# A change to a kernel

A Trainium2 kernel in raw Bass. Each change is traced through the code before it is run; then its result is given, and at the end why.

## The inputs

From the reference program:

~~~python
kernel_name = 'mk_conv_attn_hybrid_d2_conv_nchw128_r4_6133c3'
~~~

The reference program's inputs, by name, type and shape:

~~~text
x: float32 [16, 32, 56, 56]
L0_conv_w2: float32 [32, 32, 1, 3]
L0_conv_p6w: float32 [1, 32, 7, 1]
L0_conv_w7: float32 [32, 1, 1, 5]
L0_conv_w8: float32 [32, 1, 5, 5]
L0_conv_p9w: float32 [1, 1, 7, 32]
L1_attn_Wq: float32 [32, 32]
L1_attn_bq: float32 [32]
L1_attn_Wk: float32 [32, 32]
L1_attn_bk: float32 [32]
L1_attn_Wv: float32 [32, 32]
L1_attn_bv: float32 [32]
L1_ffn_router_w: float32 [32, 8]
L1_ffn_router_b: float32 [8]
L1_ffn_expert_w: float32 [8, 32, 32]
L1_ffn_expert_b: float32 [8, 32]
~~~

## The kernel

This version passes the check below. Parts that the changes do not touch are left out, as marked.

~~~python
import math
from contextlib import ExitStack
from typing import NamedTuple
import numpy as np
import concourse.bass as bass
from concourse import mybir
F32 = mybir.dt.float32
F16 = mybir.dt.float16
ALU = mybir.AluOpType
ACT = mybir.ActivationFunctionType
AX = mybir.AxisListType
N, C, H, W = 16, 32, 56, 56
# ... lines 13 to 17 left out
NT = T // TILE
# ... lines 19 to 118 left out
def prepare(nc, x, wts, scr):
    with ExitStack() as ctx:
# ... lines 121 to 180 left out
        psT = ps("psT", [P, 2, 512])
        psG = ps("psG", [P, 512])
        psQ = ps("psQ", [P, 3, 512])
        names = ("w_in w_zero w_dve w_pe x_in xi_used t2_zero xp_ready stat_var stat_std conv3_full conv5_full "
                 "q_full t2_ready t_full t_free gram_done lhs10_ready x1_ready tok_out tk_in tm_cen tm_sq tm_var "
                 "tm_std taps_done gram_out gram_sum xh_ready y_high res_ready res_out val_ready val_out y16_ready k_full ks_ready ks_out u_hi "
                 "u_ready us_out order")
        (w_in, w_zero, w_dve, w_pe, x_in, xi_used, t2_zero, xp_ready, stat_var, stat_std, conv3_full, conv5_full,
         q_full, t2_ready, t_full, t_free, gram_done, lhs10_ready, x1_ready, tok_out, tk_in, tm_cen, tm_sq,
# ... lines 190 to 199 left out
        TSETS = G * NT + NT
# ... lines 201 to 213 left out
        def yrows(ap, row, col, rows=TR):
            a = row * YW + col
            return ap[..., a:a + rows * YW].rearrange("p (r w) -> p r w", w=YW)[:, :, 0:W]
        @block.sync
        def _(sp):
            def load(g):
                sp.dma_start(XI, x_g[bass.ds(g, 1)].rearrange("a p t -> (a p) t")).then_inc(x_in, 16)
            load(0)
            for dst, name in ((ident, "ident"), (ident16, "ident16"), (eye4, "eye4"), (w8s, "w8s"), (w8e, "w8e"),
                              (w7e, "w7e")):
                sp.dma_start(dst[:], wts[name]).then_inc(w_in, 16)
            sp.dma_start(p6[:], wts["p6"]).then_inc(w_in, 16)
            sp.dma_start(p9[:].rearrange("p a c -> p (a c)"), wts["p9"]).then_inc(w_in, 16)
            sp.wait_ge(w_zero, 1)
            sp.dma_start(lhs2[0:C, 0, :], wts["w2t"][0]).then_inc(w_in, 16)
            sp.dma_start(lhs2[C:2 * C, 0, :], wts["w2t"][2]).then_inc(w_in, 16)
            sp.dma_start(lhs2[0:C, 1, :], wts["w2t"][1]).then_inc(w_in, 16)
            sp.dma_start(wqk[1:C, :, :], wts["wqk"][1:C, :].rearrange("p (a c) -> p a c", a=2)).then_inc(w_in, 16)
            sp.dma_start(wqk[0:1, :, :], wts["bqk"].rearrange("p (a c) -> p a c", a=2)).then_inc(w_in, 16)
            sp.dma_start(wqk0[1:C, :, :], wts["wqk"][0:1, :].broadcast_to([C - 1, 2 * C]).rearrange(
                "p (a c) -> p a c", a=2)).then_inc(w_in, 16)
            def fill_stacks(g, h):
                a, z = (0, XS_CUT) if h == 0 else (XS_CUT, XS_LEN)
                for n, s in STRIP_ORDER:
                    sp.dma_start(XS[C * s:C * s + C, n, a:z],
                                 Xp[C * n:C * n + C, 2 * s + a:2 * s + z]).then_inc(xs_in[h], 16)
            def fill_stacks2(g, h):
                a, z = (0, YS_CUT) if h == 0 else (YS_CUT, YS_LEN)
                sp.wait_ge(t2_ready, g * NT + (3 if h == 0 else NT))
                for n, s in STRIP_ORDER:
                    sp.dma_start(T2S[C * s:C * s + C, n, a:z],
                                 T2[C * n:C * n + C, YW * s + a:YW * s + z]).then_inc(t2s_in[h], 16)
            def store_keys(m, n, z):
                r = m * G + n
                sp.wait_ge(ks_ready, (r + 1) * KSETS)
                sp.dma_start(image("ks", r), z.KS).then_inc(ks_out, 16)
            def store_queries(m, n, z):
                r = m * G + n
                sp.wait_ge(u_ready, (r + 1) * QSETS)
                sp.dma_start(image("us", r), z.US).then_inc(us_out, 16)
            def store_stacks(m, n, z):
                store_keys(m, n, z)
                store_queries(m, n, z)
            def step(g, new, old, more):
                m = g - 1
                if old and not new:
                    for n in range(G):
                        store_stacks(m, n, own[n])
                    return
                if old:
                    sp.wait_ge(conv5_full, g * NT)
                    fill_stacks(g, 1)
                    fill_stacks2(g, 0)
                    store_stacks(m, 0, first[0])
                    sp.wait_ge(tok_out, m * 16 + 16)
                else:
                    sp.wait_ge(xp_ready, 1)
                    fill_stacks(0, 0)
                    fill_stacks(0, 1)
                    fill_stacks2(0, 0)
                fill_stacks2(g, 1)
                if old:
                    store_keys(m, 1, first[1])
                if more:
                    sp.wait_ge(gram_done, (g + 1) * 2 * G)
                    load(g + 1)
                if old:
                    store_queries(m, 1, first[1])
                    store_stacks(m, 2, first[2])
                if more:
                    sp.wait_ge(xp_ready, g + 2)
                    sp.wait_ge(conv5_full, g * NT + 4)
                    fill_stacks(g + 1, 0)
                if old:
                    store_stacks(m, 3, first[3])
            steps(step)
            for done in (res_out, val_out, ks_out, us_out):
                sp.wait_ge(done, N * 16)
        @block.tensor
        def _(pe):
# ... lines 294 to 299 stand in the diff
                    for n in range(G):
                        last = nc.tensor.matmul(psA[C * n:C * n + C, i % 2, 0:TILE], lhs2[:, j, :],
                                                xrows(XS[:, n], XTOP + TR * i, XLEFT - 1 + j),
                                                start=(j == 0), stop=(j == 1))
                last.then_inc(conv3_full, 1)
            def turn_stack(g, n, h):
                for k in HALVES[h]:
# ... lines 307 to 312 stand in the diff
                    last.then_inc(t_full, 1)
            def correlate(g, n, h):
                place = (h * G + n) % 2
                pe.wait_ge(t_free, g * TSETS + turned_set(n, h, HALVES[h][-1]) + 1)
                for i in range(G * len(HALVES[h])):
                    q = i % G
                    last = nc.tensor.matmul(psG[C * q:C * q + C, n * P:(n + 1) * P], TT[0:GR, place, i, 0:C],
                                            TT[0:GR, place, i, :], start=(h == 0 and n == 0 and i < G),
                                            stop=(h == 1 and n == G - 1 and i >= G * (len(HALVES[h]) - 1)))
                    if i == G * len(HALVES[h]) - 1:
                        last.then_inc(gram_done, 1)
            def conv5(g, i, taps=range(7), beside=()):
                if i >= 2 and taps[0] == 0:
                    pe.wait_ge(x1_ready, g * NT + i - 1)
                for j in taps:
                    if j == 5 and i in (0, 2):
                        pe.wait_ge(t2s_in[i // 2], (g + 1) * STRIPS)
                    for n in range(G):
                        o = psA[C * n:C * n + C, (NT + i) % 2, 0:TILE]
                        if j < 5:
                            w, v = lhs8[:, j, :], xrows(XS[:, n], TR * i + 2 * j, 2)
                        else:
                            w, v = lhs10[:, j - 5, n, :], yrows(T2S[:, n], TR * i + YTOP * (6 - j), YLEFT)
                        last = nc.tensor.matmul(o, w, v, start=(j == 0), stop=(j == 6))
                    if j == 6:
                        last.then_inc(conv5_full, 1)
                    if j - taps[0] < len(beside):
                        part, *args = beside[j - taps[0]]
                        part(*args)
            def mix(g):
                for i in range(2):
                    pe.wait_ge(gram_out, g * 2 + i + 1)
                    nc.tensor.matmul(psT[:, i], adder[:], (gsb, gT)[i][:], start=True, stop=True).then_inc(gram_sum, 1)
            def turn_output(g):
                pe.wait_ge(x1_ready, g * NT + NT)
                for k in range(NT):
                    u = G * NT + k
                    pe.wait_ge(t_free, g * TSETS + u - 1)
                    for q in range(min(G, NC - G * k)):
                        a = (G * k + q) * P
                        last = nc.tensor.transpose(psT[:, u % 2, q * P:(q + 1) * P], X1[:, a:a + P], ident[:])
                    last.then_inc(t_full, 1)
            def turn_keys(m, n, s, z):
                r = m * G + n
                if s == 0:
                    pe.wait_ge(y16_ready, r + 1)
                if r >= 1:
                    pe.wait_ge(u_ready, r * QSETS - 2 + s)
                o = psQ[:, s % 3].bitcast(F16)
                for q in range(min(8, JC - 8 * s)):
                    j = 8 * s + q
                    last = nc.tensor.transpose(o[:, q * P:(q + 1) * P], z.Y16[:, j * P:(j + 1) * P], ident16[:])
                last.then_inc(k_full, 1)
            def queries(m, n, i, z):
                r = m * G + n
                if i == 0:
                    pe.wait_ge(ks_ready, (r + 1) * KSETS)
                    if r >= 1:
                        pe.wait_ge(u_ready, r * QSETS)
                elif i == 3:
                    pe.wait_ge(u_ready, r * QSETS + 1)
                o, k = psQ[:, (KSETS + i) % 3, 0:QTILE], z.KS[:, i * QTILE:(i + 1) * QTILE]
                nc.tensor.matmul(o, mhi[:], k, start=True, stop=False)
                nc.tensor.matmul(o, mlo[:], k, start=False, stop=True).then_inc(q_full, 1)
            def step(g, new, old, more):
                m = g - 1
                def keys_of(n):
                    return [(turn_keys, m, n, s, first[n]) for s in range(KSETS)] if old else []
                def queries_of(n):
                    return [(queries, m, n, i, first[n]) for i in range(QSETS)] if old else []
                def run(parts):
                    for part, *args in parts:
                        part(*args)
                if not new:
                    for n in range(G):
                        for s in range(KSETS):
                            turn_keys(m, n, s, own[n])
# ... lines 390 to 397 stand in the diff
                turn_stack(g, 2, 0)
                correlate(g, 1, 0)
                turn_stack(g, 3, 0)
                correlate(g, 2, 0)
                run(keys_of(0))
                correlate(g, 3, 0)
                for i in range(3, NT):
                    conv3(g, i)
                    run(queries_of(0)[i - 3:i - 2])
                turn_stack(g, 0, 1)
                turn_stack(g, 1, 1)
                correlate(g, 0, 1)
                turn_stack(g, 2, 1)
                correlate(g, 1, 1)
                run(keys_of(1))
                turn_stack(g, 3, 1)
                correlate(g, 2, 1)
                run(queries_of(1)[0:2])
                correlate(g, 3, 1)
                run(queries_of(1)[2:4])
                pe.wait_ge(t2_ready, g * NT + NT)
                conv5(g, 0, range(0, 2))
                mix(g)
                conv5(g, 0, range(2, 5))
                conv5(g, 1, range(0, 5))
                pe.wait_ge(lhs10_ready, g + 1)
                for i in range(2):
                    conv5(g, i, range(5, 7))
                between = {2: keys_of(2), 3: queries_of(2)}
                for i in range(2, NT - 1):
# ... lines 428 to 434 stand in the diff
            pe.wait_ge(w_dve, 2)
            steps(step)
        @block.scalar
        def _(act):
            def to_t2(g, i):
                if i == 0:
                    act.wait_ge(t2_zero, 1)
                    if g > 0:
                        act.wait_ge(taps_done, g)
                        for h in range(2):
                            act.wait_ge(t2s_in[h], g * STRIPS)
                act.wait_ge(conv3_full, g * NT + i + 1)
                nc.scalar.activation(yrows(T2[:], YTOP + TR * i, YLEFT),
                                     psA[:, i % 2, 0:TILE].rearrange("p (r w) -> p r w", w=W),
                                     ACT.Copy).then_inc(t2_ready, 1)
            def turned(g, n, h, part=slice(None)):
                place = (h * G + n) % 2
                if h * G + n >= 2:
                    act.wait_ge(gram_done, g * 2 * G + h * G + n - 1)
                else:
                    act.wait_ge(xi_used, g + 1)
                for k in HALVES[h][part]:
                    u = turned_set(n, h, k)
                    a = G * (k - HALVES[h][0])
                    act.wait_ge(t_full, g * TSETS + u + 1)
                    nc.scalar.activation(TT[0:GR, place, a:a + G, :], psT[0:GR, u % 2].rearrange("p (q s) -> p q s", q=G),
                                         ACT.Copy).then_inc(t_free, 1)
            def squares(m, n, z):
                if n >= 1 and z is first[n]:
                    act.wait_ge(ks_out, m * G * 16 + n * 16)
                act.wait_ge(tm_cen, m * G + n + 1)
                nc.scalar.activation(z.SQ, z.XH, ACT.Square).then_inc(tm_sq, 1)
            def deviations(m, n):
                act.wait_ge(tm_var, m * G + n + 1)
                nc.scalar.activation(lrs[:], lvar[:], ACT.Sqrt).then_inc(tm_std, 1)
            def high_parts(m, n, z):
                r = m * G + n
                if r >= 1 and z is first[n]:
                    act.wait_ge(k_full, r * KSETS)
                act.wait_ge(xh_ready, r + 1)
                nc.scalar.activation(z.Y[:, :, :, 0, :], z.XR, ACT.Copy).then_inc(y_high, 1)
            def keys(m, n, z):
                for s in range(KSETS):
                    a = 8 * s * P
                    w = min(8 * P, TQ - a)
                    act.wait_ge(k_full, (m * G + n) * KSETS + s + 1)
                    nc.scalar.activation(z.KS[:, a:a + w], psQ[:, s % 3].bitcast(F16)[:, 0:w], ACT.Copy).then_inc(ks_ready, 1)
            def query_high(m, n, tiles, z):
                if n >= 1 and z is first[n]:
                    act.wait_ge(us_out, m * G * 16 + n * 16)
                for i in tiles:
                    act.wait_ge(q_full, (m * G + n) * QSETS + i + 1)
                    nc.scalar.activation(z.US[:, i * QTILE:(i + 1) * QTILE], psQ[:, (KSETS + i) % 3, 0:QTILE],
                                         ACT.Copy).then_inc(u_hi, 1)
            def step(g, new, old, more):
                m = g - 1
                if old and not new:
                    def images(part, *ns):
                        for n in ns:
                            part(m, n, own[n])
                    def root(n):
                        deviations(m, n)
                    def queries_high(n):
                        query_high(m, n, range(QSETS), own[n])
                    images(squares, 0, 1)
                    root(0)
                    images(high_parts, 0)
                    images(squares, 2)
                    root(1)
                    images(keys, 0)
                    images(high_parts, 1)
                    images(squares, 3)
                    root(2)
                    queries_high(0)
                    images(high_parts, 2)
                    images(keys, 1)
                    root(3)
                    queries_high(1)
                    images(high_parts, 3)
                    images(keys, 2)
                    queries_high(2)
                    images(keys, 3)
                    queries_high(3)
                    return
                if old:
# ... lines 520 to 527 stand in the diff
                if old:
                    deviations(m, 0)
                turned(g, 1, 0)
                if old:
                    high_parts(m, 0, first[0])
                turned(g, 2, 0)
                turned(g, 3, 0)
                if old:
                    keys(m, 0, first[0])
                for i in range(3, NT):
                    to_t2(g, i)
                    if old:
                        query_high(m, 0, (i - 3,), first[0])
                turned(g, 0, 1, slice(0, 2))
                if old:
                    squares(m, 1, first[1])
                turned(g, 0, 1, slice(2, None))
                turned(g, 1, 1, slice(0, 2))
                if old:
                    deviations(m, 1)
                turned(g, 1, 1, slice(2, None))
                if old:
                    high_parts(m, 1, first[1])
                turned(g, 2, 1)
                if old:
                    keys(m, 1, first[1])
                turned(g, 3, 1)
                if old:
                    query_high(m, 1, range(QSETS), first[1])
                    squares(m, 2, first[2])
                    deviations(m, 2)
                    high_parts(m, 2, first[2])
                if more:
                    act.wait_ge(stat_var, g + 2)
                    nc.scalar.activation(rs[:], var[:], ACT.Sqrt).then_inc(stat_std, 1)
                if old:
                    keys(m, 2, first[2])
                    query_high(m, 2, range(QSETS), first[2])
                    squares(m, 3, first[3])
# ... lines 567 to 573 stand in the diff
                    u = G * NT + k
                    q = min(G, NC - G * k)
                    act.wait_ge(t_full, g * TSETS + u + 1)
                    v = psT[:, u % 2, 0:q * P].rearrange("p (q n c) -> p n q c", n=G, c=C)
                    nc.scalar.activation(TK[:, :, G * k:G * k + q, :], v[:, 0:2], ACT.Copy)
                    nc.scalar.activation(TM[:, :, G * k:G * k + q, :], v[:, 2:G], ACT.Copy).then_inc(t_free, 1)
                if old:
                    act.wait_ge(ks_out, m * G * 16 + G * 16)
                    act.wait_ge(us_out, m * G * 16 + G * 16)
            act.wait_ge(stat_var, 1)
            nc.scalar.activation(rs[:], var[:], ACT.Sqrt).then_inc(stat_std, 1)
            steps(step)
        @block.gpsimd
        def _(pool):
            def store_tokens(m, n, z, more):
                r = m * G + n
                pool.wait_ge(res_ready, r + 1)
                pool.dma_start(image("res", r), z.TK.rearrange("p k c -> p (k c)")).then_inc(res_out, 16)
                pool.wait_ge(val_ready, r + 1)
                pool.dma_start(image("val", r), z.XH.rearrange("p k c -> p (k c)")).then_inc(val_out, 16)
                if n < 2 and more:
                    if n == 0:
                        pool.wait_ge(tok_out, m * 16 + 16)
                    pool.wait_ge(res_out, m * G * 16 + (n + 1) * 16)
                    pool.dma_start(TK[:, n].rearrange("p k c -> p (k c)"), image("tokens", r + 2)).then_inc(tk_in, 16)
            def step(g, new, old, more):
                if old:
                    for n in range(G):
                        pool.wait_ge(xh_ready, (g - 1) * G + n + 1)
                        z = first[n] if new else own[n]
                        nc.gpsimd.tensor_tensor(z.TK, z.TK, z.XH, ALU.add).then_inc(res_ready, 1)
                        store_tokens(g - 1, n, z, new)
            steps(step)
        @block.vector
        def _(dve):
            added = [0]
            done = [0]
            base = [0]
            def mark(ins):
                done[0] += 1
                return ins.then_inc(order, 1)
            def settled():
                dve.wait_ge(order, base[0] + done[0])
            def link(ins):
                mark(ins)
                settled()
            nc.vector.memset(lhs2[:], 0.0)
            nc.vector.memset(wqk[:], 0.0)
            nc.vector.memset(wqk0[:], 0.0).then_inc(w_zero, 1)
            nc.vector.memset(Xp[:], 0.0)
            nc.vector.memset(T2[:], 0.0).then_inc(t2_zero, 1)
            nc.vector.memset(X1[:, T:NC * P], 0.0)
            nc.vector.memset(lhs10[:], 0.0).then_inc(w_zero, 1)
            dve.wait_ge(w_zero, 2)
            dve.wait_ge(w_in, 16 * NW)
            for s in range(G):
                nc.vector.tensor_copy(adder[:, C * s:C * s + C], eye4[:])
            for i in range(5):
                nc.vector.tensor_scalar(lhs8[:, i, :], eye4[:], w8s[:, i:i + 1], None, ALU.mult)
            nc.vector.tensor_scalar(w7d[:], eye4[0:C], w7e[0:C, 2:3], None, ALU.mult)
            for i in range(2):
                link(nc.vector.tensor_scalar(p69[:, i, :], p9[:, i, :], p6[:, i:i + 1],
                                             -1.0 / math.sqrt(H * W * C * 7), ALU.mult, ALU.mult))
            link(nc.vector.tensor_tensor(wqk[:], wqk[:], wqk0[:], ALU.subtract))
            for i in range(2):
                link(nc.vector.transpose(wqkT[:, i, :], wqk[:, i, :]))
            for i in range(2):
                for s in range(G):
                    last = nc.vector.tensor_copy(wqkT4[:, i, s, :], wqkT[:, i, :])
            last.then_inc(w_dve, 1)
            dve.wait_ge(w_pe, 1)
            link(nc.vector.tensor_scalar(mfull[:], psG[:, 0:P], 1.0 / math.sqrt(C), None, ALU.mult))
            link(nc.vector.tensor_copy(mhi[:], mfull[:]))
            link(nc.vector.tensor_tensor(mlo[:], mfull[:], mhi[:], ALU.subtract))
            for w in (mhi, mlo):
                for h in range(2):
                    for q in range(2):
                        a = (2 * q + 1 - h) * C
                        link(nc.vector.memset(w[P // 2 * h:P // 2 * h + P // 2, a:a + C], 0.0))
                    link(nc.vector.memset(w[P // 2 * h + C:P // 2 * h + C + 1, :], 0.0))
# ... lines 654 to 679 left out
            def centre(m, n, z):
                lsum = lsums[n % 2]
                if n < 2 or z is not first[n]:
                    dve.wait_ge(t_free, m * TSETS + TSETS)
# ... lines 684 to 712 left out
            def taps_row(rows):
                dve.wait_ge(x1_ready, added[0])
# ... lines 715 to 739 left out
            def step(g, new, old, more):
# ... lines 741 to 744 left out
                def add(tiles):
                    for i in tiles:
                        dve.wait_ge(conv5_full, g * NT + i + 1)
                        v = X1[:, i * TILE:(i + 1) * TILE]
                        nc.vector.tensor_tensor(v, psA[:, (NT + i) % 2, 0:TILE], v, ALU.add).then_inc(x1_ready, 1)
# ... lines 750 to 771 left out
                if new:
                    dve.wait_ge(xp_ready, g + 1)
                    if old:
                        dve.wait_ge(t_full, g * TSETS)
# ... lines 776 to 808 left out
                if more:
# ... lines 810 to 814 left out
                if more:
                    statistics(g + 1, range(4, NT))
                add((1,))
                if more:
# ... lines 819 to 837 left out
                if more:
# ... lines 839 to 1268 left out
def finish(nc, scr, out, fin):
    with ExitStack() as ctx:
# ... lines 1271 to 1346 left out
        def _(pe):
# ... lines 1348 to 1398 left out
            def step(n, c, r):
# ... lines 1400 to 1403 left out
                more = n + 1 < N
                def ahead(chunks):
                    if more:
# ... lines 1407 to 1651 left out
~~~

## The check

Each version is built for the chip and then run in the instruction-level simulator with its race detector on. The run must end, and the outputs must be finite and agree with the reference within bounds. A version can fail by a data race, a semaphore race, a deadlock, NaN or inf, wrong values, a read of memory that it has not written, or a refusal by the build. The simulator fills memory that was never written with NaN and refuses most reads of bytes that still belong to an earlier tile.

## Change 1, to the kernel above

~~~diff
--- before.py
+++ after.py
@@ -294,6 +294,8 @@
             def conv3(g, i):
                 if i in (0, 3):
                     pe.wait_ge(xs_in[i // 3], (g + 1) * STRIPS)
+                if i < 2 and g > 0:
+                    pe.wait_ge(x1_ready, g * NT - 1 + i)
                 if i >= 2:
                     pe.wait_ge(t2_ready, g * NT + i - 1)
                 for j in range(2):
@@ -307,6 +309,8 @@
                     u = turned_set(n, h, k)
                     if u >= 2:
                         pe.wait_ge(t_free, g * TSETS + u - 1)
+                    elif g > 0:
+                        pe.wait_ge(t_free, g * TSETS)
                     for q in range(G):
                         a = (XTOP + 2 * (G * k + q)) * XW
                         last = nc.tensor.transpose(psT[0:GR, u % 2, q * P:(q + 1) * P], XS[:, n, a:a + GR], ident[:])
@@ -390,8 +394,9 @@
                         for i in range(QSETS):
                             queries(m, n, i, own[n])
                     return
-                for i in range(3):
-                    conv3(g, i)
+                if not old:
+                    for i in range(3):
+                        conv3(g, i)
                 turn_stack(g, 0, 0)
                 turn_stack(g, 1, 0)
                 correlate(g, 0, 0)
@@ -428,7 +433,12 @@
                     conv5(g, i, beside=between.get(i, ()))
                 conv5(g, NT - 1, range(0, 4))
                 conv5(g, NT - 1, range(4, 7), keys_of(3))
+                if more:
+                    conv3(g + 1, 0)
                 run(queries_of(3))
+                if more:
+                    conv3(g + 1, 1)
+                    conv3(g + 1, 2)
                 turn_output(g)
             pe.wait_ge(w_dve, 1)
             nc.tensor.matmul(psG[:, 0:P], wqkT4[:, 0], wqkT4[:, 1], start=True, stop=True).then_inc(w_pe, 1)
@@ -520,8 +530,9 @@
                     act.wait_ge(t_free, g * TSETS)
                     act.dma_start(tok_g[bass.ds(m, 1), :, 2:G].rearrange("a p n f -> (a p) n f"),
                                   TM.rearrange("p n k c -> p n (k c)")).then_inc(tok_out, 16)
-                for i in range(3):
-                    to_t2(g, i)
+                if not old:
+                    for i in range(3):
+                        to_t2(g, i)
                 if old:
                     squares(m, 0, first[0])
                 turned(g, 0, 0)
@@ -567,7 +578,14 @@
                     deviations(m, 3)
                     high_parts(m, 3, first[3])
                     keys(m, 3, first[3])
+                if more:
+                    to_t2(g + 1, 0)
+                if old:
                     query_high(m, 3, range(QSETS), first[3])
+                if more:
+                    to_t2(g + 1, 1)
+                    to_t2(g + 1, 2)
+                if old:
                     act.wait_ge(res_out, m * G * 16 + G * 16)
                 act.wait_ge(conv5_full, g * NT + NT)
                 for k in range(NT):
~~~

### Trace

1. The diff, in order.
 - PE `conv3`: new wait on `x1_ready` of `g*NT - 1 + i` for i = 0, 1 and g > 0 (psA banks 0, 1).
 - PE `turn_stack`: new wait `t_free >= g*TSETS` for sets u = 0, 1 (psT banks 0, 1).
 - PE `step`: the first three `conv3` stay only when `not old`.
 - PE tail: `conv3(g+1, 0)` before `queries_of(3)`; `conv3(g+1, 1)` and `conv3(g+1, 2)` before `turn_output`.
 - ACT head: `to_t2` 0..2 only when `not old`.
 - ACT tail: `to_t2(g+1, 0)` before `query_high(m, 3, ...)`, then `to_t2(g+1, 1)` and `to_t2(g+1, 2)`. They write T2, read psA and increment `t2_ready`.

2. Is each tile done once per group? NT is 7: sizes 56 by 56 with `T // TILE`, and the 3/4 splits agree. Step 0 (old false) does conv3(0, 0..2), then conv3(1, 0..2) at its tail. Step 1 skips 0..2 and begins at `for i in range(3, NT)`. A middle step does the same. The last new step has `more` false, so no conv3 for a group past the end. ACT mirrors this. `conv3_full` and `t2_ready` each gain 7 per group, in order of i.

3. psA bank 0. conv5 uses `(NT + i) % 2`: tile 5 is in bank 0, tile 6 in bank 1. conv3(g+1, 0) writes bank 0. Its last reader is `add` of tile 5, which raises `x1_ready` to g*7+6. The wait with g' = g+1 is g'*7 - 1 = g*7+6, an exact match. For g = 0 the value is 6.

4. psA bank 1. conv3(g+1, 1) waits `x1_ready >= g'*7` = g*7+7, which is `add` of tile 6. conv3(g+1, 2) goes back to bank 0 and waits `t2_ready >= g'*7 + 1`, so ACT has read tile 0. conv3(g', 3) in the next step waits g'*7+2. Each wait names the last reader of its bank. PE against DVE in bank 0 and PE against ACT in bank 1 are therefore kept apart, as the PSUM page of the Trainium skill requires for two engines in one bank and quadrant.

5. psT after the move. Before, `turn_stack` sets 0 and 1 of group g were covered because conv3(g, 2) waited for a `t2_ready` that ACT raised after its output copies. That cover is gone: ACT now raises it before those copies. The added `elif g > 0: pe.wait_ge(t_free, g * TSETS)` takes its place. Per group `t_free` gets 28 + 7 = 35 = TSETS, and output sets 33 and 34 sit in banks 1 and 0. Waiting for all 35 covers both banks, and set 2 waits g*35+1 as before.

6. Could psT be hit the other way? `turn_output` begins at u = 28 and waits `t_free >= g*35 + 27`; the new conv3 calls do not use psT. TT writing still follows `xi_used` or `gram_done` and is not moved.

7. XS reads moved earlier. conv3(g+1, 0) waits `xs_in[0] >= (g+2)*STRIPS`, filled by `fill_stacks(g + 1, 0)`. SP issues that after `conv5_full >= g*NT + 4`, as before. Tiles 0..2 use only the half under `xs_in[0]`. The other half is filled only after SP's `conv5_full, g * NT` in the next step, possibly while tiles 0..2 are read; but the earlier placement likewise had no wait on `xs_in[1]` until tile 3.

8. Can SP reach that fill while PE stands at conv3(g+1, 0)? Before it SP needs `t2_ready >= g*NT + NT`, `gram_done`, `us`/`ks` of images 0, 1 and 2, `tok_out`, `xp_ready >= g+2` and conv5 tile 3. Image 2's queries are in `between` on PE, and `query_high(m, 2, ...)` precedes the new ACT work. ACT's `stat_std` for g+1 comes before image 2's keys. `store_stacks(m, 3, ...)` stands after the fill, so image 3 is not needed. Where DVE raises `xp_ready` is left out.

9. T2 overwritten earlier. `to_t2(g+1, 0)` waits `taps_done >= g+1` and both `t2s_in[h] >= (g+1)*STRIPS`. The SP copies of group g's T2 have then landed and the DVE taps are finished. conv5 of group g reads T2S, not T2. T2S is rewritten by `fill_stacks2(g+1, 0)`, behind SP's `conv5_full >= (g+1)*NT`, so raising `t2_ready` early does not free that copy.

10. Deadlock between PE and ACT at the tail? PE: keys of image 3, conv5(6), conv3(g+1, 0), queries 3, conv3 1, conv3 2, outputs. ACT: `keys(m, 3)`, to_t2 0, query_high 3, to_t2 1, 2, then the output copies.
 - conv3 0 needs adds only up to tile 5; to_t2 0 then needs `conv3_full` g'*7+1. Available.
 - Query 3 of image 3 waits `u_ready >= r*QSETS + 1`, which needs DVE's low part after ACT's `u_hi`. ACT is past to_t2 0 and into query_high by then, so it is served.
 - conv3 1 follows the queries; to_t2 1 follows query_high. conv3 2 needs to_t2 0 only.
 - Outputs follow on both sides.
 No cycle between the two.

11. Does DVE join a cycle? It would if DVE did image 3's low parts before `taps_done` of g, or before the add of tile 5: ACT would hold query_high behind to_t2 0. PE issues conv5 tile 5 well before keys 3, and `turn_output` reads X1 on `x1_ready` alone, which suggests that taps contributing to X1 precede the last add. The DVE order itself is in lines left out. The calls placed before and after `queries_of(3)` match an order with tile 5 and the taps early. No printed line shows a cycle. If tile 6's add comes after the low parts, conv3 1 still stands after the queries, which is safe.

12. Step 0 tail: `old` is false, so ACT goes from the Sqrt for `stat_std` straight to to_t2(1, 0), with `taps_done >= 1` and `conv3_full >= 8`. PE does conv3(1, 0) after conv5(0, 6) with `x1_ready >= 6`. ACT has raised `stat_std` already, so Xp for group 1 does not depend on the moved work.

13. Waits lost with the removed blocks. The ACT head keeps `t_free >= g*TSETS` before the TM DMA. The next `to_t2(g', 3)` needs `conv3_full` g'*7+4. SP's `t2_ready >= g*NT + 3` for the strip copies is met earlier, with the same data. All semaphores count up from one engine or are waited for at full DMA totals, so no new ambiguous wait appears. `if g > 0` with a derived index has a counterpart in `r >= 1` over `m * G + n`, and operand shapes are unchanged.

14. Weighing. The riskiest new accesses are conv3(g+1, 0) into bank 0, closed by `x1_ready >= g'*NT - 1`, and the early T2 write, closed by `taps_done` and `t2s_in`. The psT cover that vanished is restored by the new `elif`. What remains is a hang through unprinted DVE order, with no line to support it. The forecast is a pass.

Verdict before the run: it passes the check (chance of passing: 80 in 100).

### Result

The version passed the check. It also gave the right result on a Trainium2 chip.

## Why change 1 passed

A near version failed with a data race:

~~~text
PsumBankConflict: PSUM bank conflict (core 0): PE WRITE(psT) and the earlier Activation READ(psT) both use PSUM bank 2, partitions 0-31, and nothing orders them: the earlier instruction is Activation instruction #54 and engine PE is only synchronized with Activation instructions through #52.
Prior Instruction I-3235 : ACT Activation out=[dt.float32@sb_stacks2_set+2148:[[14176, 128], [800, 2], [1, 32]]] in=[dt.float32@psT_set+64:[[1024, 128], [1, 64]], 0, 1, 0] func=ActivationFunctionType.Copy  update:S[t_free]++1
[cut]
~~~

From that version to this one:

~~~diff
--- before.py
+++ after.py
@@ -308,6 +308,8 @@
                 for k in HALVES[h]:
                     u = turned_set(n, h, k)
-                    if u >= 2 or g > 0:
+                    if u >= 2:
                         pe.wait_ge(t_free, g * TSETS + u - 1)
+                    elif g > 0:
+                        pe.wait_ge(t_free, g * TSETS)
                     for q in range(G):
                         a = (XTOP + 2 * (G * k + q)) * XW
~~~

Moving `conv3` tiles 0 to 2 ahead of `turn_output` removes the old cover of psT. Before, `conv3(g, 2)` waited for a `t2_ready` that ACT raised after its output copies. Now those tiles are finished before the output copies.

A group has 4*7 + 7 = 35 sets in psT. Because 35 is odd, the last output set, u = 34, and the next group's set 0 both use bank `u % 2` = 0. The formula `g * TSETS + u - 1` assumes that the previous user of the bank lies two sets back. Across the group edge it lies one set back. At u = 0 the formula gives 35g - 1, which covers only sets up to 33.

The near version used that formula at `u >= 2 or g > 0`. Its message matches: the unordered reader is Activation #54, 64 elements at psT_set+64 with `t_free` incremented. That is the TM copy of a one-chunk set, likely set 34. PE was synchronized only through #52, likely the TM copy of set 33.

The passing branch `elif g > 0` waits for `g * TSETS`, so set 34 has been read. Set 1 already got 35g from the old formula. That the two sets share a bank comes from the code. That engines must be kept apart per bank and quadrant comes from the PSUM page and the message.

The trace in hindsight. The forecast was right. Step 5 decided it: it names the lost `t2_ready` cover, the 35 sets, sets 33 and 34 in banks 1 and 0, and the `elif` wait for all 35. It did not say that the general formula would fall one short at u = 0, which the near run shows. Recounted values such as g*7+6, g*35+27 and `conv3_full` 8 agree with the code. Steps 8, 9 and 11 rested in part on left-out DVE lines (`xp_ready`, `taps_done`, the order of low parts and adds), and step 7 on the unprinted `XS_CUT`. The pass settles the hang doubt of step 11 for this build, and the chip result was also right.

To carry over. When work is moved across a group edge in a kernel that alternates two PSUM banks, list the waits that covered the edge, and recompute "two sets back" there: where the set number u restarts at 0 in each group and the bank is `u % 2`, with an odd number of sets per group, the first set reuses the bank of the very last one.
